# A change to a kernel

A Trainium2 kernel in raw Bass. Each change is traced through the code before it is run; then its result is given, and at the end why.

## The inputs

From the reference program:

~~~python
kernel_name = 'mk_vit_tower_d4_tok_img1024_r4_1d1927'
~~~

The reference program's inputs, by name, type and shape:

~~~text
x: float32 [16, 3, 96, 96]
L0_tok_cls_token: float32 [1, 1, 256]
L0_tok_cls_pos_embedding: float32 [1, 1, 256]
L0_tok_ln1_g: float32 [768]
L0_tok_ln1_b: float32 [768]
L0_tok_W: float32 [768, 256]
L0_tok_bias: float32 [256]
L0_tok_ln2_g: float32 [256]
L0_tok_ln2_b: float32 [256]
L0_attn_Wq: float32 [256, 256]
L0_attn_bq: float32 [256]
L0_attn_Wk: float32 [256, 256]
L0_attn_bk: float32 [256]
L0_attn_Wv: float32 [256, 256]
L0_attn_bv: float32 [256]
L0_attn_Wo: float32 [256, 256]
L0_attn_bo: float32 [256]
L0_attn_Weq: float32 [256, 256]
L0_attn_beq: float32 [256]
L0_attn_Wek: float32 [256, 256]
L0_attn_bek: float32 [256]
L0_attn_amp_w: float32 [16, 256]
L0_attn_amp_b: float32 [16]
L0_attn_ph_w: float32 [16, 256]
L0_attn_ph_b: float32 [16]
L0_attn_mix_w: float32 [16, 16, 16]
L0_attn_mix_b: float32 [16, 16]
L0_attn_ln_g: float32 [256]
L0_attn_ln_b: float32 [256]
L0_ffn_router_weight: float32 [16, 256]
L0_ffn_router_bias: float32 [16]
L0_ffn_gate_up_proj: float32 [16, 256, 512]
L0_ffn_gate_up_bias: float32 [16, 512]
L0_ffn_down_proj: float32 [16, 256, 256]
L0_ffn_down_bias: float32 [16, 256]
L1_attn_wq: float32 [2, 256, 128]
L1_attn_wk: float32 [2, 256, 128]
L1_attn_wv: float32 [2, 256, 128]
L1_attn_wo: float32 [2, 128, 256]
L1_ffn_Wr: float32 [256, 8]
L1_ffn_W1: float32 [8, 256, 352]
L1_ffn_W2: float32 [8, 256, 352]
L1_ffn_W3: float32 [8, 352, 256]
L2_attn_Wq: float32 [256, 256]
L2_attn_bq: float32 [256]
L2_attn_Wk: float32 [256, 256]
L2_attn_bk: float32 [256]
L2_attn_Wv: float32 [256, 256]
L2_attn_bv: float32 [256]
L2_attn_Wo: float32 [256, 256]
L2_attn_bo: float32 [256]
L2_ffn_w_ln1: float32 [256]
L2_ffn_w_ln2: float32 [256]
L2_ffn_W_kvd: float32 [256, 64]
L2_ffn_W_qd: float32 [256, 64]
L2_ffn_W_ku: float32 [64, 128]
L2_ffn_W_qu: float32 [64, 128]
L2_ffn_W_vu: float32 [64, 256]
L2_ffn_W_ropeq: float32 [64, 128]
L2_ffn_W_ropek: float32 [256, 128]
L2_ffn_W_o: float32 [256, 256]
L2_ffn_Wg_s: float32 [256, 256]
L2_ffn_Wu_s: float32 [256, 256]
L2_ffn_Wd_s: float32 [256, 256]
L2_ffn_Wg_r: float32 [7, 256, 256]
L2_ffn_Wu_r: float32 [7, 256, 256]
L2_ffn_Wd_r: float32 [7, 256, 256]
L2_ffn_W_router: float32 [256, 7]
L2_ffn_routing_bias: float32 [7]
L3_attn_in_proj_weight: float32 [768, 256]
L3_attn_in_proj_bias: float32 [768]
L3_attn_out_proj_weight: float32 [256, 256]
L3_attn_out_proj_bias: float32 [256]
L3_ffn_router_w: float32 [8, 256]
L3_ffn_w1: float32 [8, 256, 1024]
L3_ffn_w2: float32 [8, 1024, 256]
~~~

## The kernel

This version passes the check below. Parts that the changes do not touch are left out, as marked.

~~~python
from contextlib import ExitStack
import numpy as np
import concourse.bass as bass
from concourse import mybir
F32 = mybir.dt.float32
F32R = mybir.dt.float32r
U32 = mybir.dt.uint32
ALU = mybir.AluOpType
ACT = mybir.ActivationFunctionType
AX = mybir.AxisListType
P = 128
IMAGES, SEQ, D = 16, 37, 256
GRID, PATCH, CHANNELS = 6, 16, 3
PATCH_DIM = CHANNELS * PATCH * PATCH
TOKENS = IMAGES * SEQ
TILES = -(-TOKENS // P)
PADDED = TILES * P
LAST = TOKENS - (TILES - 1) * P
HALF = TOKENS // 2
Q_COLS = PADDED + 64
KT = D // P
PK = PATCH_DIM // P
HEADS, HD = 16, 16
HPT = P // HD
EPS = 1e-5
REP = 3
BLOCKS = -(-HEADS // REP)
PAIR = 64 + SEQ
L0_E, L0_TOP, L0_ALPHA, L0_LIMIT = 16, 4, 1.702, 7.0
L0_BIASES = 4
L1_E, L1_HID, L1_PAD = 8, 352, 384
# ... lines 32 to 38 stand in the diff
    for name, width in parts:
        out[name] = (at, width)
        at += width
    return out, at
# ... lines 43 to 52 left out
WEIGHT_FROM, WEIGHT_COLS = offsets([p for parts in WEIGHTS.values() for p in parts])
WEIGHT_AT, FIRST_COLS = offsets(WEIGHTS["tok"] + WEIGHTS["l0"])
# ... lines 55 to 57 left out
for layer in ("l1", "l3"):
    WEIGHT_AT.update({n: (FIRST_COLS + at, width) for n, (at, width) in offsets(WEIGHTS[layer])[0].items()})
WEIGHT_ROOM = FIRST_COLS + max(offsets(WEIGHTS[layer])[1] for layer in ("l1", "l3"))
COL_AT, COL_COLS = offsets([
    ("ln1_g", PK), ("ln1_b", PK), ("l0_bq", 2), ("l0_bk", 2), ("l0_beq", 2), ("l0_bek", 2), ("l0_bv", 2),
    ("l2_bq", 2), ("l2_bk", 2), ("w_ln1", 2), ("w_ln2", 2), ("l3_bq", 2), ("l3_bk", 2)])
ROW_AT, ROW_COLS = offsets([
    ("cls", D), ("cls_pos", D), ("tok_b", D), ("ln2_g", D), ("ln2_b", D), ("l0_bv", D), ("l0_bo", D),
    ("l0_ln_g", D), ("l0_ln_b", D), ("l0_mixb", 2 * D), ("l0_ampphb", 2 * HEADS), ("l0_rb", L0_E),
    ("l2_bv", D), ("l2_bo", D), ("mla_rb", 8), ("l3_bv", D), ("l3_bo", D)])
CONST_AT, CONST_COLS = offsets([
# ... lines 69 to 77 stand in the diff
    f = np.float32
    c = {}
    i128 = np.arange(P)
    c["ident"] = np.eye(P, dtype=f)
    c["ones"] = np.ones((P, P), f)
    c["before"] = (i128[:, None] < i128[None, :]).astype(f)
    c["headmask"] = (i128[:, None] // HD == np.arange(HPT)[None]).astype(f)
    c["headmask4"] = (i128[:, None] // HD % 4 == np.arange(4)[None]).astype(f)
    c["vmask37"] = (i128[:, None] // SEQ == np.arange(HEADS)[None] % REP).astype(f)
    c["vmask16"] = (i128[:, None] // HD == np.arange(HEADS)[None] % HPT).astype(f)
    q = np.where(i128 % 64 < SEQ, i128 % 64, 0)
    j = np.arange(SEQ)
# ... lines 90 to 112 left out
    omega = (f(1.0) / np.power(f(10000.0), np.arange(D // 4, dtype=f) / f(D // 4 - 1))).astype(f)
    yy, xx = np.meshgrid(np.arange(GRID), np.arange(GRID), indexing="ij")
    ya, xa = yy.reshape(-1, 1) * omega[None], xx.reshape(-1, 1) * omega[None]
    pe = np.concatenate([np.sin(xa), np.cos(xa), np.sin(ya), np.cos(ya)], 1).astype(f)
    rows = np.zeros((PADDED, D), f)
    patch, cls, valid = (np.zeros(PADDED, f) for _ in range(3))
    for b in range(IMAGES):
        rows[b * SEQ + 1:(b + 1) * SEQ] = pe
        patch[b * SEQ + 1:(b + 1) * SEQ] = 1
        cls[b * SEQ] = 1
    valid[:TOKENS] = 1
    c["pe"] = tiled(rows)
# ... lines 125 to 132 stand in the diff
    c["slot_no"] = np.tile(np.arange(1, 5, dtype=f)[None], (P, 1))
    c["tile_from"] = np.tile(np.arange(8, dtype=f)[None] * P, (P, 1))
    c["tile_no"] = np.tile(np.arange(40, dtype=f)[None], (P, 1))
# ... lines 136 to 142 stand in the diff
def tiled(rows):
    n = rows.shape[1]
    return np.ascontiguousarray(rows.reshape(-1, P, n).transpose(1, 0, 2)).reshape(P, -1)
def ordered(eng, sem, start=0):
    count = [0]
    def signal(ins):
        ins.then_inc(sem, 1)
        count[0] += 1
    def wait():
        eng.wait_ge(sem, start + count[0])
    def link(ins):
        signal(ins)
        wait()
    return link, signal, wait, count
def spread(ap, pattern, shape, **sizes):
    return ap.rearrange(pattern, **sizes).broadcast_to(shape)
def pipeline(eng, total, late, step, first=None):
# ... lines 160 to 169 left out
def build(nc, a, out):
    with ExitStack() as ctx:
        names = set()
        retired = []
        def sb(name, shape, dt=F32, where=ctx):
            return where.enter_context(nc.sbuf_tensor(name, shape, dt))
        def sem(name, where=None):
            assert name not in names
            names.add(name)
            if where is None:
                return ctx.enter_context(nc.semaphore(name))
            retired.append(nc.alloc_semaphore(name))
            return retired[-1]
# ... lines 183 to 186 left out
        ps = ctx.enter_context(nc.psum_tensor("ps", [P, 8, 512], F32))
# ... lines 188 to 191 left out
        h = sb("h", [P, TILES, D])
        xn = sb("xn", [P, TILES, D])
        x_fm = sb("x_fm", [P, KT, PADDED])
        v_dram = nc.dram_tensor("v_scratch", [PADDED, D], F32).ap()
        x_dram = nc.dram_tensor("x_scratch", [PADDED, D], F32).ap()
        y_dram = nc.dram_tensor("y_scratch", [PADDED * L3_TOP, D], F32).ap()
        def weight(name, k=KT):
            at, width = WEIGHT_AT[name]
            return w_sb[:, at:at + width].rearrange("p (k n) -> p k n", k=k)
        def col(name, i=0, n=1):
            at = COL_AT[name][0] + i
            return col_sb[:, at:at + n]
        def row(name, n=None):
            at, width = ROW_AT[name]
            return row_sb[:, at:at + (n or width)]
        def const(name):
            at, width = CONST_AT[name]
            return const_sb[:, at:at + width]
        ident = const("ident")
        loaded = {n: sem(f"loaded_{n}") for n in [*WEIGHTS, "cols", "tok_rows", "rows", "ident", "consts"]}
        norm = {n: sem(f"norm_{n}") for n in ("chain", "var", "rstd", "normed", "turned", "copied_a", "copied_v")}
# ... lines 213 to 216 left out
        def group_stats(dve, link, signal, wait, bufs, src, tiles, s_var, rms=False, parts=1):
# ... lines 218 to 223 left out
            wait()
            for t in range(t0, t1):
                signal(dve.bn_aggr(mv[:, t, :], stats[:, t, 0:parts, :]))
            wait()
# ... lines 228 to 238 left out
        def norm_parts(src, dst, rms=False, scale=None):
# ... lines 240 to 244 left out
            def vector(dve, ready=lambda dve, g: None):
                link, signal, wait, count = ordered(dve, norm["chain"], done["chain"])
# ... lines 247 to 259 left out
                for g, tiles in enumerate(GROUPS):
                    ready(dve, g)
                    group_stats(dve, link, signal, wait, bufs, src, tiles, norm["var"], rms)
# ... lines 263 to 306 left out
        def load(sp, layer):
            parts = WEIGHTS[layer]
            to, at = WEIGHT_AT[parts[0][0]][0], WEIGHT_FROM[parts[0][0]][0]
            width = sum(WEIGHT_FROM[parts[-1][0]]) - at
            sp.dma_start(w_sb[:, to:to + width], a["weights"][:, at:at + width]).then_inc(loaded[layer], 16)
        l0_width, l3_width = 3 * KT * D, 4096
        expert_w = sb("expert_w", [P, 2, 4096])
        s_w = [sem("expert_w0"), sem("expert_w1")]
# ... lines 315 to 318 left out
        def tokens():
            with ExitStack() as st:
# ... lines 321 to 324 left out
                s_pat = [sem(f"tok_pat{t}") for t in range(TILES)]
                s_chain, s_var, s_rstd, s_normed, s_turned, s_fm, s_fm_v, s_mm, s_fix, s_var2, s_rstd2, s_gain = (
                    sem(f"tok_{n}") for n in ("chain", "var", "rstd", "normed", "turned", "fm", "fm_v", "mm", "fix",
                                              "var2", "rstd2", "gain"))
                vector, gpsimd, tensor, scalar = norm_parts(h, xn)
                ACT_K = 4
                with nc.Block() as block:
# ... lines 332 to 407 left out
                    def _(dve):
                        link, signal, wait, count = ordered(dve, s_chain)
# ... lines 410 to 488 left out
        def placed_values(tag, where):
# ... lines 490 to 496 left out
            def place(sp, heads):
                src = v_dram[0:TOKENS, :].rearrange("(b j) (h d) -> j b h d", j=SEQ, h=HEADS)
                sp.wait_ge(s_clear, 2)
                for hd in heads:
                    at = hd % REP * SEQ
# ... lines 502 to 504 left out
        def attend(tag, placed, later, ctx_fm, q_fm, k_fm, eq_fm=None, ek_fm=None, mask=None, mask_op=None, scale=1.0):
            pairs = IMAGES // 2
# ... lines 507 to 512 left out
            v_bd, _, s_placed, _, place = placed
# ... lines 514 to 670 left out
        def project(tag, layer, jobs, v_terms, v_bias=None, v_tm=None, pads=(), between=None, prepare=None, then=None, split=None,
# ... lines 672 to 676 left out
            RING = 4
# ... lines 678 to 979 left out
                    sem(f"l1_{n}", st) for n in ("scores", "chain", "probs", "pt", "pfm", "av", "ctx",
                                                 "ct", "ctfm", "total"))
# ... lines 982 to 1272 left out
                sem(f"{tag}_r{n}", st) for n in ("mm", "chain", "raw", "exp", "fronts", "gates"))
# ... lines 1274 to 1371 left out
        def first_split(tag, mt, where, clipped=False):
# ... lines 1373 to 1388 left out
        def experts(tag, w_in, E, mt, gates, routing, split, clipped=False, down_b=None, residual=None, shared=None,
                    following=None):
# ... lines 1391 to 1682 left out
        def tiled_experts(tag, w_in, E, top, widths, router, bias=None, clipped=False, down_b=None, following=None):
            NT = (TOKENS * top + E * (P - 1)) // P
            RING, ROWS, YS = 4, 4, 3
            MT, H = len(widths), sum(widths)
# ... lines 1687 to 1696 left out
            with ExitStack() as st:
# ... lines 1698 to 1741 left out
                    sem(f"{tag}_r{n}", st) for n in ("mm", "chain", "raw", "exp", "tables", "zero", "chosen", "cnt",
                                                     "expert", "in", "marks", "hits", "sums", "rows", "to",
                                                     "xd"))
# ... lines 1745 to 1761 left out
                with nc.Block() as block:
# ... lines 1763 to 1781 left out
                    def _(pool):
# ... lines 1783 to 1791 left out
                        marks_5 = marks[:, :, :, :].rearrange("p (i t) c n -> p i t c n", i=top)
                        in_4 = in_tile[:, :, :].rearrange("p (i t) n -> p i t n", i=top)
# ... lines 1794 to 1815 left out
                    def _(pe):
# ... lines 1817 to 1824 left out
                        flat = chosen[:, :, :].rearrange("p t e -> p (t e)")
                        wide = (TILES + 1) * E
# ... lines 1827 to 1958 left out
                    def _(dve):
                        link, signal, wait, _ = ordered(dve, s_chain)
                        red3 = spread(red[:, :], "p (t o) -> p t o", [P, TILES, E], o=1)
                        score = lg[:, :, :]
                        signal(dve.tensor_scalar(spare[:, :], const("spare")[:, 0:NT], float(PADDED - NT * P), None,
                                                 ALU.add))
# ... lines 1965 to 1989 left out
                        valid = spread(const("valid"), "p (t o) -> p t o", [P, TILES, E], o=1)
                        def by_rank():
                            rank = ranks(tag, st, link, signal, dve, score, E)
# ... lines 1993 to 2005 left out
                        def by_limit():
                            for t in range(TILES):
                                signal(dve.max(best[:, t, :], score[:, t, :]))
                            wait()
                            limit = spread(best[:, :, top - 1], "p (t o) -> p t o", [P, TILES, E], o=1)
                            dve.wait_ge(s_zero, 3)
# ... lines 2012 to 2023 left out
                            dve.sem_inc(s_chosen, 1)
                            slot = running_sum()
                            wide = [P, top, TILES, E]
# ... lines 2027 to 2036 left out
                        dve.wait_ge(s_cnt, 1)
                        total = ps[:, 6, TILES * E:(TILES + 1) * E]
                        before = ps[:, 6, 0:TILES * E].rearrange("p (t e) -> p t e", t=TILES)
# ... lines 2040 to 2046 left out
                        signal(dve.tensor_scalar(past[:, :], ends[0:NT, :], const("spare")[0:NT, 0:1], None, ALU.is_le))
# ... lines 2048 to 2052 left out
                        dve.tensor_scalar(tile_e[:, :], number[:, :], float(E - 1), None, ALU.min).then_inc(s_expert, 1)
# ... lines 2054 to 2061 left out
                        shape = [P, top * TILES, NT]
                        dve.tensor_tensor(in_tile[:, :, :], spread(tile_of[:, :], "p (n o) -> p n o", shape, o=1),
                                          spread(const("tile_no")[:, 0:NT], "p (a n) -> p a n", shape, a=1),
                                          ALU.is_equal).then_inc(s_in, 1)
                        link(dve.scalar_tensor_tensor(out=row_of[:, :], in0=tile_of[:, :], scalar=-float(P),
                                                      in1=at[:, :], op0=ALU.mult, op1=ALU.add))
                        shape = [P, TILES, P]
                        for i in range(top):
                            own = row_of[:, i * TILES:(i + 1) * TILES]
                            dve.tensor_tensor(hits[:, i, :, :],
                                              spread(const("within")[:, 0:P], "p (a r) -> p a r", shape, a=1),
                                              spread(own, "p (t o) -> p t o", shape, o=1), ALU.is_equal)\
                                .then_inc(s_hits, 1)
                        raise_scores()
                        dve.wait_ge(s_sums, 1)
                        sums_ps = ps[:, 7, 0:2 * NT].rearrange("p (c n) -> p c n", c=2)
                        dve.tensor_copy(rows_u[:, :, 0], sums_ps[:, 0, :]).then_inc(s_rows, 1)
# ... lines 2079 to 2083 left out
                        dve.scalar_tensor_tensor(out=rows_u[:, :, 1], in0=sums[:, 0, :], scalar=float(NT * P - PADDED),
                                                 in1=to_row[:, :], op0=ALU.add, op1=ALU.add).then_inc(s_to, 1)
                        shares()
                        def between(n):
                            if n < len(pairs):
                                dve.tensor_scalar(diag[:, n, :], ident, share[:, n // TILES, n % TILES:n % TILES + 1], None,
                                                  ALU.mult).then_inc(s_diag, 1)
# ... lines 2091 to 2095 left out
                        for n in range(NT):
# ... lines 2097 to 2121 left out
                            for rows, c0, c1 in parts:
                                dve.tensor_tensor(hid[0:rows, n % 2, c0:c1], ps[0:rows, 1, c0:c1],
                                                  gate_sb[0:rows, n % 2, c0:c1], ALU.mult).then_inc(s_hid, 1)
# ... lines 2125 to 2127 left out
                        def ready(dve, g):
                            dve.wait_ge(s_sum, g + 1)
                            for t in range(*GROUPS[g]):
                                x = h[0:real[t], t, :]
                                signal(dve.tensor_tensor(x, ps[0:real[t], 4 + t // 2, (t % 2) * D:(t % 2 + 1) * D], x,
                                                         ALU.add))
# ... lines 2134 to 2185 stand in the diff
                        def fetch_expert(n):
                            w, s_here, _ = w_slot(n)
                            sp.dma_start(w[:, 0:width], a["l3_experts"][n, :, :]).then_inc(s_here, 16)
                        sp.dma_start(x_dram.rearrange("(t p) d -> p t d", p=P), xn[:, :, :]).then_inc(s_xd, 16)
                        for n in range(2, E):
# ... lines 2191 to 2207 stand in the diff
                        router = weight("l3_router")
                        for t in range(TILES):
                            for k in range(KT):
# ... lines 2211 to 2235 stand in the diff
                                w, s_here, value = w_slot(e)
                                pe.wait_ge(s_here, value)
                                pe.wait_ge(s_xfm, e + 1)
                                for j in range(MT // 2):
                                    if e >= 1:
# ... lines 2241 to 2260 stand in the diff
                                pe.wait_ge(s_yfm, 2 * e + 2)
                                if e >= 1:
                                    pe.wait_ge(s_ytm, e)
# ... lines 2264 to 2270 stand in the diff
                                w = w_slot(e)[0]
                                for m in range(KT):
                                    if e >= 1:
                                        pe.wait_ge(s_yfm, 2 * (e - 1) + m + 1)
# ... lines 2275 to 2291 stand in the diff
                        for e in range(E):
                            for j in range(MT // 2):
                                act.wait_ge(s_up, e * 4 + j + 1)
                                if e >= 2 and j == 0:
# ... lines 2296 to 2301 stand in the diff
                        dve.wait_ge(s_mm, 1)
# ... lines 2303 to 2369 stand in the diff
                                    dve.wait_ge(s_up, 4 * (n - 1))
                                dve.tensor_copy(xp_fm[:, n % 2, :, :].rearrange("p k c -> p (k c)"),
                                                ps[:, 0, 0:KT * CHUNK]).then_inc(s_xfm, 1)
                            if n >= 2:
                                e = n - 2
                                dve.wait_ge(s_yt, e + 1)
                                if e >= 2:
                                    dve.wait_ge(s_y[e % 2], 32 * (e // 2))
                                dve.tensor_copy(y_tm[:, e % 2, :, :].rearrange("p q d -> p (q d)"), ps[0:HCH, 7, :])\
                                    .then_inc(s_ytm, 1)
                            if 1 <= n <= E:
                                e = n - 1
                                for m in range(KT):
                                    dve.wait_ge(s_down, 2 * e + m + 1)
# ... lines 2384 to 2425 stand in the diff
            k_fm = sb("l0_k_fm", [P, KT, PADDED], where=st)
            placed = placed_values("l0a", st)
            with ExitStack() as st2:
                v_fm = sb("l0_v_fm", [P, KT, PADDED], where=st2)
# ... lines 2430 to 2439 left out
        at = WEIGHT_AT["l0_down_b"][0]
# ... lines 2441 to 2443 left out
        with ExitStack() as st:
# ... lines 2445 to 2449 left out
            v_img, s_vimg = sb("l1_v_img", [P, IMAGES, D], where=st), sem("l1_vimg", st)
# ... lines 2451 to 2621 left out
~~~

## The check

Each version is built for the chip and then run in the instruction-level simulator with its race detector on. The run must end, and the outputs must be finite and agree with the reference within bounds. A version can fail by a data race, a semaphore race, a deadlock, NaN or inf, wrong values, a read of memory that it has not written, or a refusal by the build. The simulator fills memory that was never written with NaN and refuses most reads of bytes that still belong to an earlier tile.

## Change 1, to the kernel above

~~~diff
--- before.py
+++ after.py
@@ -32,7 +32,7 @@
 L2_E = 8
 L3_E, L3_FF, L3_TOP = 8, 1024, 2
 CHUNK = TOKENS * L3_TOP // L3_E
-HCH = CHUNK // 2
+HCH = 80
 L3_GROUPS = -(-SEQ // 4)
 def offsets(parts):
     at, out = 0, {}
@@ -69,9 +69,9 @@
     ("ident", P), ("half", 2), ("minus_half", 2), ("ones", P), ("before", P), ("headmask", HPT), ("headmask4", 4), ("vmask37", HEADS), ("vmask16", HEADS),
     ("decay", SEQ), ("sparse", SEQ), ("causal", SEQ), ("cos1", SEQ), ("sin1", SEQ), ("cos2", SEQ),
     ("sin2", SEQ), ("pe", TILES * D), ("is_patch", TILES), ("is_cls", TILES), ("valid", TILES),
-    ("earlier16", 256), ("earlier8", 64), ("earlier7", 49), ("within", CHUNK), ("chunk_at", L3_E),
+    ("earlier8", 64), ("earlier7", 49), ("within", P),
     ("token_no", 2 * TILES), ("slot_no", 4), ("tile_from", 8), ("tile_no", 40), ("spare", 40), ("upto8", 64),
-    ("upto16", 256)])
+    ("upto16", 256), ("in_halves", 2 * HCH)])
 FIRST_CONST = CONST_AT["ones"][0]
 FIRST_ROW = ROW_AT["l0_bv"][0]
 def constants():
@@ -125,8 +125,8 @@
     for name, v in (("is_patch", patch), ("is_cls", cls), ("valid", valid)):
         c[name] = np.ascontiguousarray(v.reshape(TILES, P).T)
     c["half"], c["minus_half"] = np.full((P, 2), 0.5, f), np.full((P, 2), -0.5, f)
-    c["within"] = np.tile(np.arange(CHUNK, dtype=f)[None], (P, 1))
-    c["chunk_at"] = np.tile(np.arange(L3_E, dtype=f)[None] * CHUNK, (P, 1))
+    c["within"] = np.tile(np.arange(P, dtype=f)[None], (P, 1))
+    c["in_halves"] = np.tile(np.concatenate([np.arange(HCH), np.arange(CHUNK - HCH, CHUNK)]).astype(f)[None], (P, 1))
     numbers = np.ones((P, TILES, 2), f)
     numbers[:, :, 0] = np.arange(PADDED, dtype=f).reshape(TILES, P).T
     c["token_no"] = numbers
@@ -136,7 +136,7 @@
     c["spare"] = (np.arange(40)[None] * P + i128[:, None]).astype(f)
     for e in (16, 8):
         c[f"upto{e}"] = np.tile((np.arange(e)[None] <= np.arange(e)[:, None]).astype(f).reshape(1, -1), (P, 1))
-    for e in (16, 8, 7):
+    for e in (8, 7):
         lower = (np.arange(e)[None] < np.arange(e)[:, None]).astype(f)
         c[f"earlier{e}"] = np.tile(lower.reshape(1, -1), (P, 1))
     return np.concatenate([c[n].reshape(P, -1) for n in CONST_AT], 1).astype(f)
@@ -2134,52 +2134,67 @@
                             wait()
                         vector(dve, ready)
         def chunked_experts():
-            E = L3_E
+            E, top = L3_E, L3_TOP
             RING, ROWS = 4, 4
+            ROUND = float(3 * 2 ** 22)
             base = list(fetched)
             width = KT * L3_FF + L3_FF // P * D
             MT = L3_FF // P
+            HALVES = (0, CHUNK - HCH)
+            real = [P if t < TILES - 1 else LAST for t in range(TILES)]
+            pairs = [(i, t) for i in range(top) for t in range(TILES)]
             with ExitStack() as st:
                 lg = sb("l3_lg", [P, TILES, E], where=st)
-                cnt = sb("l3_cnt", [P, TILES, E], where=st)
-                pick = sb("l3_pick", [P, 2, TILES, E], where=st)
-                tmp = sb("l3_tmp", [P, TILES, E], where=st)
-                chosen = sb("l3_chosen", [P, TILES, E], where=st)
+                tables = sb("l3_tables", [P, 2, P], F32R, where=st)
+                chosen = sb("l3_chosen", [P, TILES + 1, E], F32R, where=st)
+                pick = sb("l3_pick", [P, top, TILES, E], where=st)
+                picked = sb("l3_picked", [P, top, TILES, E], where=st)
+                scores = sb("l3_scores", [P, top, TILES, E], where=st)
                 offs = sb("l3_offs", [P, E, E], where=st)
                 off = sb("l3_off", [P, E], where=st)
-                tot = sb("l3_tot", [P, E], where=st)
-                place = sb("l3_place", [P, 2, TILES], where=st)
-                place_in = sb("l3_place_in", [P, E, 2, TILES], where=st)
-                best = sb("l3_best", [P, 2, TILES], where=st)
-                share = sb("l3_share", [P, 2, TILES], where=st)
+                at_e = sb("l3_at_e", [P, TILES, E], where=st)
+                at, nearest, chunk_of, row_of = (sb(f"l3_{n}", [P, top * TILES], where=st)
+                                                 for n in ("at", "nearest", "chunk_of", "row_of"))
+                in_chunk = sb("l3_in_chunk", [P, top * TILES, E], where=st)
+                marks = sb("l3_marks", [P, top * TILES, 2, E], F32R, where=st)
+                hits = sb("l3_hits", [P, top, TILES, 2 * HCH], F32R, where=st)
+                tokens_at = sb("l3_tokens_at", [HCH, 2, E], where=st)
+                rows_u = sb("l3_rows_u", [HCH, 2, 2, E], U32, where=st)
+                best = sb("l3_best", [P, top, TILES], where=st)
+                share = sb("l3_share", [P, top, TILES], where=st)
+                diag = sb("l3_diag", [P, top * TILES, P], where=st)
                 more_w = sb("l3_more_w", [P, 2, 4096], where=st)
-                first_hit = sb("l3_first_hit", [P, TILES, CHUNK], where=st)
-                hits = sb("l3_hits", [P, 2, TILES, CHUNK], F32R, where=st)
-                token_no = sb("l3_token_no", [P, TILES, 2], F32R, where=st)
-                sums = sb("l3_sums", [HCH, 2, 2], where=st)
-                rows_f = sb("l3_rows_f", [HCH, 2, 2], where=st)
-                rows_u = sb("l3_rows_u", [HCH, E, 2, 2], U32, where=st)
                 xp_tm = sb("l3_xp_tm", [HCH, ROWS, 2, D], where=st)
                 xp_fm = sb("l3_xp_fm", [P, 2, KT, CHUNK], where=st)
                 hid = sb("l3_hid", [P, 2, MT, CHUNK], where=st)
                 y_fm = sb("l3_y_fm", [P, 2, KT, CHUNK], where=st)
                 y_tm = sb("l3_y_tm", [HCH, 2, 2, D], where=st)
-                back = sb("l3_back", [P, 2, TILES, D], where=st)
-                s_mm, s_chain, s_m, s_cnt, s_e, s_idx, s_xd, s_no, s_hits, s_sums, s_rows = (
-                    sem(f"l3r_{n}", st) for n in ("mm", "chain", "m", "cnt", "e", "idx", "xd", "no", "hits", "sums",
-                                                  "rows"))
+                back = sb("l3_back", [P, top, TILES, D], where=st)
+                s_mm, s_chain, s_tables, s_zero, s_chosen, s_cnt, s_in, s_marks, s_hits, s_sums, s_rows, s_to, s_xd, s_e, s_idx = (
+                    sem(f"l3r_{n}", st) for n in ("mm", "chain", "tables", "zero", "chosen", "cnt", "in", "marks", "hits",
+                                                  "sums", "rows", "to", "xd", "e", "idx"))
                 s_more = [sem(f"l3c_more{u}", st) for u in range(2)]
                 s_x = [sem(f"l3c_x{u}", st) for u in range(ROWS)]
                 s_y = [sem(f"l3c_y{u}", st) for u in range(2)]
                 s_xt, s_xfm, s_up, s_hid, s_down, s_yfm, s_yt, s_ytm = (
                     sem(f"l3c_{n}", st) for n in ("xt", "xfm", "up", "hid", "down", "yfm", "yt", "ytm"))
                 s_back = [sem(f"l3b_back{t}", st) for t in range(TILES)]
-                s_add, s_out = sem("l3b_add", st), sem("l3b_out", st)
+                s_diag, s_sum, s_add, s_out = (sem(f"l3b_{n}", st) for n in ("diag", "sum", "add", "out"))
                 def w_slot(n):
                     slot, turn = n % RING, n // RING
                     if slot < 2:
                         return expert_w[:, slot, :], s_w[slot], (base[slot] + turn + 1) * 16
                     return more_w[:, slot - 2, :], s_more[slot - 2], (turn + 1) * 16
+                def finish(eng, tiles):
+                    for u in range(2):
+                        eng.wait_ge(s_y[u], 32 * (E // 2))
+                    for t in tiles:
+                        eng.dma_start(back[0:real[t], :, t, :],
+                                      y_dram.rearrange("(i t p) d -> p i t d", i=top, p=P)[0:real[t], :, t, :])\
+                            .then_inc(s_back[t], 16)
+                    for t in tiles:
+                        eng.wait_ge(s_add, t + 1)
+                        eng.dma_start(out[t * P:t * P + real[t], :], h[0:real[t], t, :]).then_inc(s_out, 16)
                 with nc.Block() as block:
                     @block.sync
                     def _(sp):
@@ -2191,17 +2206,7 @@
                             if n >= RING:
                                 sp.wait_ge(s_down, 2 * (n - RING + 1))
                             fetch_expert(n)
-                        for u in range(2):
-                            sp.wait_ge(s_y[u], 32 * (E // 2))
-                        for t in range(TILES):
-                            rows = P if t < TILES - 1 else LAST
-                            sp.dma_start(back[0:rows, :, t, :],
-                                         y_dram.rearrange("(i t p) d -> p i t d", i=2, p=P)[0:rows, :, t, :])\
-                                .then_inc(s_back[t], 16)
-                        for t in range(TILES):
-                            rows = P if t < TILES - 1 else LAST
-                            sp.wait_ge(s_add, 2 * t + 2)
-                            sp.dma_start(out[t * P:t * P + rows, :], h[0:rows, t, :]).then_inc(s_out, 16)
+                        finish(sp, range(0, TILES, 2))
                         sp.wait_ge(s_out, 16 * TILES)
                     @block.tensor
                     def _(pe):
@@ -2211,25 +2216,25 @@
                                 mm = pe.matmul(ps[:, 0, t * E:(t + 1) * E], x_fm[:, k, t * P:(t + 1) * P],
                                                router[:, k, :], start=(k == 0), stop=(k == KT - 1))
                         mm.then_inc(s_mm, 1)
-                        pe.wait_ge(s_m, 1)
+                        pe.wait_ge(s_tables, 2)
+                        pe.wait_ge(s_zero, 1)
+                        pe.wait_ge(s_chosen, 1)
                         flat = chosen[:, :, :].rearrange("p t e -> p (t e)")
-                        for b, table in ((1, "before"), (2, "ones")):
-                            mm = pe.matmul(ps[:, b, 0:TILES * E], const(table), flat, start=True, stop=True)
+                        wide = (TILES + 1) * E
+                        pe.matmul(ps[:, 6, 0:wide], tables[:, 0, :], flat, start=True, stop=False)
+                        for j in range(1, TILES + 1):
+                            mm = pe.matmul(ps[:, 6, j * E:wide], tables[:, 1, :], flat[:, 0:wide - j * E],
+                                           start=False, stop=(j == TILES))
                         mm.then_inc(s_cnt, 1)
-                        pe.wait_ge(s_no, 1)
-                        def row_numbers(n):
-                            pe.wait_ge(s_hits, n + 1)
-                            for q in range(2):
-                                for t in range(TILES):
-                                    rows = P if t < TILES - 1 else LAST
-                                    mm = pe.matmul(ps[0:HCH, 0, 2 * q:2 * q + 2],
-                                                   hits[0:rows, n % 2, t, q * HCH:(q + 1) * HCH],
-                                                   token_no[0:rows, t, :], start=(t == 0), stop=(t == TILES - 1))
-                            mm.then_inc(s_sums, 1)
-                        for n in range(2):
-                            if n:
-                                pe.wait_ge(s_rows, n)
-                            row_numbers(n)
+                        pe.wait_ge(s_marks, 2)
+                        pe.wait_ge(s_hits, top)
+                        for q in range(2):
+                            for j, (i, t) in enumerate(pairs):
+                                mm = pe.matmul(ps[0:HCH, 7, q * 2 * E:(q + 1) * 2 * E],
+                                               hits[0:real[t], i, t, q * HCH:(q + 1) * HCH],
+                                               marks[0:real[t], j, :, :].rearrange("p c n -> p (c n)"),
+                                               start=(j == 0), stop=(j == len(pairs) - 1))
+                        mm.then_inc(s_sums, 1)
                         for n in range(E + 2):
                             if 1 <= n <= E:
                                 e = n - 1
@@ -2241,20 +2246,20 @@
                                         pe.wait_ge(s_hid, (e - 1) * 4 + j + 1)
                                     for i in range(2):
                                         for k in range(KT):
-                                            at = k * L3_FF + (2 * j + i) * P
+                                            at_w = k * L3_FF + (2 * j + i) * P
                                             mm = pe.matmul(ps[:, 1 + j, i * CHUNK:(i + 1) * CHUNK],
-                                                           w[:, at:at + P], xp_fm[:, e % 2, k, :],
+                                                           w[:, at_w:at_w + P], xp_fm[:, e % 2, k, :],
                                                            start=(k == 0), stop=(k == KT - 1))
                                     mm.then_inc(s_up, 1)
                             if n < E:
                                 pe.wait_ge(s_x[n % ROWS], 32 * (n // ROWS + 1))
-                                pe.wait_ge(s_rows, min(n + 2, E))
                                 if n >= 1:
                                     pe.wait_ge(s_xfm, n)
                                 for k in range(KT):
                                     for q in range(2):
-                                        mm = pe.transpose(ps[:, 0, k * CHUNK + q * HCH:k * CHUNK + (q + 1) * HCH],
-                                                          xp_tm[:, n % ROWS, q, k * P:(k + 1) * P], ident[0:HCH, 0:HCH])
+                                        c = k * CHUNK + HALVES[q]
+                                        mm = pe.transpose(ps[:, 0, c:c + HCH], xp_tm[:, n % ROWS, q, k * P:(k + 1) * P],
+                                                          ident[0:HCH, 0:HCH])
                                 mm.then_inc(s_xt, 1)
                             if n >= 2:
                                 e = n - 2
@@ -2264,7 +2269,7 @@
                                 for q in range(2):
                                     for m in range(KT):
                                         mm = pe.transpose(ps[0:HCH, 7, q * D + m * P:q * D + (m + 1) * P],
-                                                          y_fm[:, e % 2, m, q * HCH:(q + 1) * HCH], ident)
+                                                          y_fm[:, e % 2, m, HALVES[q]:HALVES[q] + HCH], ident)
                                 mm.then_inc(s_yt, 1)
                             if 1 <= n <= E:
                                 e = n - 1
@@ -2275,17 +2280,21 @@
                                     for k in range(MT):
                                         if m == 0 and k % 2 == 0:
                                             pe.wait_ge(s_hid, e * 4 + k // 2 + 1)
-                                        at = KT * L3_FF + k * D + m * P
-                                        mm = pe.matmul(ps[:, 5 + m, 0:CHUNK], w[:, at:at + P],
+                                        at_w = KT * L3_FF + k * D + m * P
+                                        mm = pe.matmul(ps[:, 5 + m, 0:CHUNK], w[:, at_w:at_w + P],
                                                        hid[:, e % 2, k, :], start=(k == 0), stop=(k == MT - 1))
                                     mm.then_inc(s_down, 1)
-                            if n + 2 < E:
-                                pe.wait_ge(s_xfm, n + 1)
-                                row_numbers(n + 2)
+                        pe.wait_ge(s_diag, len(pairs))
+                        for t in range(TILES):
+                            pe.wait_ge(s_back[t], 16)
+                            for i in range(top):
+                                mm = pe.matmul(ps[:, 1 + t, 0:D], diag[0:real[t], i * TILES + t, :],
+                                               back[0:real[t], i, t, :], start=(i == 0), stop=(i == top - 1))
+                            mm.then_inc(s_sum, 1)
                     @block.scalar
                     def _(act):
-                        act.activation(token_no[:, :, :].rearrange("p t i -> p (t i)"), const("token_no"), ACT.Copy)\
-                            .then_inc(s_no, 1)
+                        for i, table in enumerate(("before", "ones")):
+                            act.activation(tables[:, i, :], const(table), ACT.Copy).then_inc(s_tables, 1)
                         act.wait_ge(s_idx, 1)
                         act.activation(share[:, 1, :], share[:, 1, :], ACT.Exp).then_inc(s_e, 1)
                         act.preload_act_table(ACT.Gelu)
@@ -2296,6 +2305,7 @@
                                     act.wait_ge(s_down, 2 * (e - 1))
                                 act.activation(hid[:, e % 2, 2 * j:2 * j + 2, :].rearrange("p i c -> p (i c)"),
                                                ps[:, 1 + j, 0:2 * CHUNK], ACT.Gelu).then_inc(s_hid, 1)
+                        finish(act, range(1, TILES, 2))
                     @block.vector
                     def _(dve):
                         link, signal, wait, count = ordered(dve, s_chain)
@@ -2303,67 +2313,59 @@
                         link(dve.tensor_copy(lg[:, :, :], ps[:, 0, 0:TILES * E].rearrange("p (t e) -> p t e", t=TILES)))
                         rank = ranks("l3", st, link, signal, dve, lg[:, :, :], E)
                         valid = spread(const("valid"), "p (t o) -> p t o", [P, TILES, E], o=1)
-                        link(dve.tensor_scalar(chosen[:, :, :], rank[:, :, :], float(L3_TOP), None, ALU.is_lt))
-                        link(dve.tensor_tensor(chosen[:, :, :], chosen[:, :, :], valid, ALU.mult))
-                        dve.sem_inc(s_m, 1)
-                        for i in range(2):
-                            link(dve.tensor_scalar(pick[:, i, :, :], rank[:, :, :], float(i), None, ALU.is_equal))
-                            link(dve.tensor_tensor(tmp[:, :, :], pick[:, i, :, :], lg[:, :, :], ALU.mult))
-                            link(dve.tensor_reduce(best[:, i, :], tmp[:, :, :], AX.X, ALU.add))
+                        link(dve.scalar_tensor_tensor(out=chosen[:, 0:TILES, :], in0=rank[:, :, :], scalar=float(top),
+                                                      in1=valid, op0=ALU.is_lt, op1=ALU.mult))
+                        dve.sem_inc(s_chosen, 1)
+                        for i in range(top):
+                            signal(dve.tensor_scalar(pick[:, i, :, :], rank[:, :, :], float(i), None, ALU.is_equal))
+                        wait()
+                        link(dve.tensor_tensor(scores[:, :, :, :], pick[:, :, :, :],
+                                               spread(lg[:, :, :], "p (a t) e -> p a t e", [P, top, TILES, E], a=1),
+                                               ALU.mult))
+                        dve.wait_ge(s_cnt, 1)
+                        total = ps[:, 6, TILES * E:(TILES + 1) * E]
+                        before = ps[:, 6, 0:TILES * E].rearrange("p (t e) -> p t e", t=TILES)
+                        link(dve.tensor_tensor(offs[:, :, :], spread(total, "p (o e) -> p o e", [P, E, E], o=1),
+                                               const("earlier8").rearrange("p (e f) -> p e f", e=E), ALU.mult))
+                        link(dve.tensor_reduce(off[:, :], offs[:, :, :], AX.X, ALU.add))
+                        link(dve.tensor_tensor(at_e[:, :, :], before,
+                                               spread(off[:, :], "p (o e) -> p o e", [P, TILES, E], o=1), ALU.add))
+                        link(dve.tensor_tensor(picked[:, :, :, :], pick[:, :, :, :],
+                                               spread(at_e[:, :, :], "p (a t) e -> p a t e", [P, top, TILES, E], a=1),
+                                               ALU.mult))
+                        link(dve.tensor_reduce(at[:, :].rearrange("p (i t) -> p i t", i=top), picked[:, :, :, :], AX.X,
+                                               ALU.add))
+                        link(dve.tensor_scalar(nearest[:, :], at[:, :], 1.0 / CHUNK, 0.5 - 0.5 / CHUNK, ALU.mult,
+                                               ALU.subtract))
+                        link(dve.tensor_scalar(nearest[:, :], nearest[:, :], ROUND, None, ALU.add))
+                        link(dve.tensor_scalar(chunk_of[:, :], nearest[:, :], ROUND, None, ALU.subtract))
+                        shape = [P, top * TILES, E]
+                        dve.tensor_tensor(in_chunk[:, :, :], spread(chunk_of[:, :], "p (n o) -> p n o", shape, o=1),
+                                          spread(const("tile_no")[:, 0:E], "p (a n) -> p a n", shape, a=1),
+                                          ALU.is_equal).then_inc(s_in, 1)
+                        link(dve.scalar_tensor_tensor(out=row_of[:, :], in0=chunk_of[:, :], scalar=-float(CHUNK),
+                                                      in1=at[:, :], op0=ALU.mult, op1=ALU.add))
+                        shape = [P, TILES, 2 * HCH]
+                        for i in range(top):
+                            own = row_of[:, i * TILES:(i + 1) * TILES]
+                            dve.tensor_tensor(hits[:, i, :, :],
+                                              spread(const("in_halves"), "p (a r) -> p a r", shape, a=1),
+                                              spread(own, "p (t o) -> p t o", shape, o=1), ALU.is_equal)\
+                                .then_inc(s_hits, 1)
+                        link(dve.tensor_reduce(best[:, :, :], scores[:, :, :, :], AX.X, ALU.add))
                         link(dve.tensor_tensor(share[:, 1, :], best[:, 1, :], best[:, 0, :], ALU.subtract))
                         dve.sem_inc(s_idx, 1)
-                        dve.wait_ge(s_cnt, 1)
-                        link(dve.tensor_copy(cnt[:, :, :], ps[:, 1, 0:TILES * E].rearrange("p (t e) -> p t e", t=TILES)))
-                        link(dve.tensor_copy(tot[:, :], ps[:, 2, 0:E]))
-                        for t in range(1, TILES):
-                            link(dve.tensor_tensor(cnt[:, t, :], cnt[:, t, :], tot[:, :], ALU.add))
-                            link(dve.tensor_tensor(tot[:, :], ps[:, 2, t * E:(t + 1) * E], tot[:, :], ALU.add))
-                        link(dve.tensor_tensor(offs[:, :, :], spread(tot[:, :], "p (o e) -> p o e", [P, E, E], o=1),
-                                                     const("earlier8").rearrange("p (e f) -> p e f", e=E), ALU.mult))
-                        link(dve.tensor_reduce(off[:, :], offs[:, :, :], AX.X, ALU.add))
-                        link(dve.tensor_tensor(cnt[:, :, :], cnt[:, :, :],
-                                                     spread(off[:, :], "p (o e) -> p o e", [P, TILES, E], o=1), ALU.add))
-                        for i in range(2):
-                            link(dve.tensor_tensor(tmp[:, :, :], pick[:, i, :, :], cnt[:, :, :], ALU.mult))
-                            link(dve.tensor_reduce(place[:, i, :], tmp[:, :, :], AX.X, ALU.add))
-                        flat = place[:, :, :].rearrange("p i t -> p (i t)")
-                        link(dve.tensor_tensor(place_in[:, :, :, :].rearrange("p e i t -> p e (i t)"),
-                                               spread(flat, "p (a n) -> p a n", [P, E, 2 * TILES], a=1),
-                                               spread(const("chunk_at"), "p (e o) -> p e o", [P, E, 2 * TILES], o=1),
-                                               ALU.subtract))
-                        def find(n):
-                            if n >= 2:
-                                dve.wait_ge(s_sums, n - 1)
-                            for t in range(TILES):
-                                signal(dve.tensor_scalar(first_hit[:, t, :], const("within"), place_in[:, n, 0, t:t + 1],
-                                                         None, ALU.is_equal))
-                            wait()
-                            for t in range(TILES):
-                                signal(dve.scalar_tensor_tensor(out=hits[:, n % 2, t, :], in0=const("within"),
-                                                                scalar=place_in[:, n, 1, t:t + 1],
-                                                                in1=first_hit[:, t, :], op0=ALU.is_equal,
-                                                                op1=ALU.subtract))
-                            wait()
-                            dve.sem_inc(s_hits, 1)
-                        def rows_of_chunk(n):
-                            dve.wait_ge(s_sums, n + 1)
-                            link(dve.tensor_copy(sums[:, :, :].rearrange("p q i -> p (q i)"), ps[0:HCH, 0, 0:4]))
-                            link(dve.tensor_tensor(rows_f[:, 0, :], sums[:, :, 0], sums[:, :, 1], ALU.mult))
-                            link(dve.scalar_tensor_tensor(out=rows_f[:, 1, :], in0=sums[:, :, 1], scalar=PADDED / 2,
-                                                          in1=rows_f[:, 0, :], op0=ALU.mult, op1=ALU.add))
-                            link(dve.tensor_scalar(rows_f[:, 1, :], rows_f[:, 1, :], PADDED / 2, None, ALU.add))
-                            dve.tensor_copy(rows_u[:, n, :, :], rows_f[:, :, :]).then_inc(s_rows, 1)
-                        find(0)
-                        rows_of_chunk(0)
-                        find(1)
-                        rows_of_chunk(1)
+                        dve.wait_ge(s_sums, 1)
+                        sums_ps = ps[0:HCH, 7, 0:4 * E].rearrange("p (q c n) -> p q c n", q=2, c=2)
+                        dve.tensor_copy(rows_u[:, 0, :, :], sums_ps[:, :, 0, :]).then_inc(s_rows, 1)
+                        link(dve.tensor_copy(tokens_at[:, :, :], sums_ps[:, :, 0, :]))
+                        dve.scalar_tensor_tensor(out=rows_u[:, 1, :, :], in0=sums_ps[:, :, 1, :], scalar=float(PADDED),
+                                                 in1=tokens_at[:, :, :], op0=ALU.mult, op1=ALU.add).then_inc(s_to, 1)
                         dve.wait_ge(s_e, 1)
                         link(dve.tensor_scalar(share[:, 0, :], share[:, 1, :], 1.0, None, ALU.add))
                         link(dve.reciprocal(share[:, 0, :], share[:, 0, :]))
                         link(dve.tensor_tensor(share[:, 1, :], share[:, 1, :], share[:, 0, :], ALU.mult))
                         for n in range(E + 2):
-                            if n + 2 < E:
-                                find(n + 2)
                             if n < E:
                                 dve.wait_ge(s_xt, n + 1)
                                 if n >= 2:
@@ -2384,42 +2386,49 @@
                                     if e >= 2 and m == 0:
                                         dve.wait_ge(s_yt, e - 1)
                                     dve.tensor_copy(y_fm[:, e % 2, m, :], ps[:, 5 + m, 0:CHUNK]).then_inc(s_yfm, 1)
-                            if n + 2 < E:
-                                rows_of_chunk(n + 2)
+                            if 1 <= n <= TILES:
+                                for j in (2 * n - 2, 2 * n - 1):
+                                    i, t = pairs[j]
+                                    dve.tensor_scalar(diag[:, j, :], ident, share[:, i, t:t + 1], None, ALU.mult)\
+                                        .then_inc(s_diag, 1)
                         for t in range(TILES):
-                            rows = P if t < TILES - 1 else LAST
-                            dve.wait_ge(s_back[t], 16)
-                            for i in range(2):
-                                if i:
-                                    dve.wait_ge(s_add, 2 * t + 1)
-                                x = h[0:rows, t, :]
-                                dve.scalar_tensor_tensor(out=x, in0=back[0:rows, i, t, :],
-                                                         scalar=share[0:rows, i, t:t + 1], in1=x,
-                                                         op0=ALU.mult, op1=ALU.add).then_inc(s_add, 1)
+                            dve.wait_ge(s_sum, t + 1)
+                            x = h[0:real[t], t, :]
+                            dve.tensor_tensor(x, ps[0:real[t], 1 + t, 0:D], x, ALU.add).then_inc(s_add, 1)
                     @block.gpsimd
                     def _(pool):
+                        pool.memset(chosen[:, TILES, :].bitcast(F32), 0.0).then_inc(s_zero, 1)
+                        pool.wait_ge(s_in, 1)
+                        wide = [P, top, TILES, E]
+                        whose = spread(const("token_no").rearrange("p (t i) -> p t i", i=2)[:, :, 0],
+                                       "p (a t o) -> p a t o", wide, a=1, o=1)
+                        which = spread(const("tile_no")[:, 0:top], "p (i a o) -> p i a o", wide, a=1, o=1)
+                        marks_5 = marks[:, :, :, :].rearrange("p (i t) c n -> p i t c n", i=top)
+                        in_4 = in_chunk[:, :, :].rearrange("p (i t) n -> p i t n", i=top)
+                        for c, what in enumerate((whose, which)):
+                            pool.tensor_tensor(marks_5[:, :, :, c, :], in_4, what, ALU.mult).then_inc(s_marks, 1)
                         pool.wait_ge(s_xd, 16)
+                        pool.wait_ge(s_rows, 1)
                         def bring(n):
-                            pool.wait_ge(s_rows, n + 1)
-                            if n >= ROWS:
-                                pool.wait_ge(s_xt, n - ROWS + 1)
                             for q in range(2):
                                 pool.indirect_dma_start(
                                     xp_tm[:, n % ROWS, q, :], None, x_dram,
-                                    bass.IndirectOffsetOnAxis(ap=rows_u[:, n, 0, q:q + 1], axis=0))\
+                                    bass.IndirectOffsetOnAxis(ap=rows_u[:, 0, q, n:n + 1], axis=0))\
                                     .then_inc(s_x[n % ROWS], 16)
-                        bring(0)
-                        bring(1)
+                        for n in range(ROWS):
+                            bring(n)
+                        pool.wait_ge(s_to, 1)
                         for n in range(E + 2):
+                            if n + ROWS < E:
+                                pool.wait_ge(s_xt, n + 1)
+                                bring(n + ROWS)
                             if n >= 2:
                                 e = n - 2
                                 pool.wait_ge(s_ytm, e + 1)
                                 for q in range(2):
                                     pool.indirect_dma_start(
-                                        y_dram, bass.IndirectOffsetOnAxis(ap=rows_u[:, e, 1, q:q + 1], axis=0),
+                                        y_dram, bass.IndirectOffsetOnAxis(ap=rows_u[:, 1, q, e:e + 1], axis=0),
                                         y_tm[:, e % 2, q, :], None).then_inc(s_y[e % 2], 16)
-                            if n + 2 < E:
-                                bring(n + 2)
         tokens()
         with ExitStack() as st:
             q_fm, eq_fm, ek_fm = (sb(f"l0_{n}", [P, KT, Q_COLS], where=st) for n in ("q_fm", "eq_fm", "ek_fm"))
~~~

### Trace

1. The hunks in order.
- Constants: HCH goes from 74 to 80 while CHUNK stays 592*2/8 = 148. "earlier16" and "chunk_at" go, "within" shrinks to 128 columns, and "in_halves" of 160 columns arrives.
- Tiles: new `tables`, `picked`, `scores`, `at_e`, `marks`, `diag` and others; the per-chunk search tiles go. `finish` is added.
- Sync: output work is split with scalar by `finish`; semaphores `s_y`, `s_back`, `s_add`, `s_out`.
- Tensor: counts in bank 6, row sums in bank 7, overlapping transposes in banks 0 and 7, a final sum in banks 1 to 5.
- Scalar: `tables`, then `finish`.
- Vector: one index computation for all chunks, `diag`, final add.
- Gpsimd: zero block, `marks`, gathers four ahead, scatters.

2. Constants. TILES = 5, PADDED = 640, LAST = 80. `HALVES = (0, CHUNK - HCH)` is (0, 68). "in_halves" holds 0..79 and then 68..147, so places 68..79 stand in both halves. This matters in step 8. The names "earlier16" and "chunk_at" may have users in left-out lines, `ranks` among them; those lines are not shown. The visible use in `tiled_experts` is `const("within")[:, 0:P]`, which the new width serves.

3. Counts. The first matmul writes `ps[:, 6, 0:48]` with `start=True`. For j = 1 the ones-table adds `flat[:, 0:40]` to columns 8..47, for j = 3 24 columns to 24..47, for j = 5 columns 0..7 to 40..47. Block t then holds earlier places in its tile plus all earlier tiles; block 5 holds the totals, provided `chosen[:, 5, :]` is zero. Does someone write it first? `pool.memset(chosen[:, TILES, :].bitcast(F32), 0.0).then_inc(s_zero, 1)` does, and PE waits on `s_zero`, `s_tables` 2 and `s_chosen`. Every written column had its bit set by the first matmul, so the later ones add.

4. Index arithmetic. With at = 148c + r, `nearest` is c + r/148 - 0.4966, which lies from c - 0.4966 to c + 0.4966. ROUND = 1.5 * 2^23 has unit spacing in fp32, so add and subtract gives c; r = 0 and r = 147 both stay clear of a tie. `row_of` is then r. Each of these reads follows a `link`. `in_chunk` is not linked but only gpsimd reads it, after `s_in` 1. The `offs`, `at_e` and `rows_u` instructions each have one PSUM input, which the Trainium skill's PSUM page allows.

5. Row sums. `marks` has c = 0 the token number and c = 1 the pick number. For q = 0 ten matmuls accumulate into `ps[0:80, 7, 0:16]`, for q = 1 into columns 16..31; the q = 0 group has ended before the second start clears bits. K is `real[t]`, 80 for t = 4, so padded tokens contribute nothing. Exactly one pick matches a given chunk and place, so each sum is one token and one pick. DVE reads bank 7 after `s_sums` 1; `rows_u[:, 0]` is the token, `rows_u[:, 1]` is pick * 640 + token, at most 1231, inside 1280 rows. The view "(i t p) d" with i = 2 agrees.
   The first y transposes into bank 7 stand behind `s_yfm` 2, incremented by DVE instructions later than those reads.

6. Gather and deadlock. Four brings go out at once. Pool at n = 0 waits `s_xt` 1 and brings 4 into slot 0; PE at n = 4 waits `s_x[0]` 64. Pool at n = 3 waits `s_xt` 4, brings 7, then waits `s_ytm` 2. PE reaches transpose 3 with chunk 3 already brought and `s_xfm` 3, and DVE gives that at n = 2 before any wait on `s_y`. DVE's first wait on `s_y[0]` 32 is at n = 4; scatter 0 at pool n = 2 needs only `s_xt` 3 and `s_ytm` 1. At the end `s_y[u]` reaches 4 * 32 = 128, what `finish` asks. No cycle appears.

7. Overlapping transposes. `c = k * CHUNK + HALVES[q]` gives bank 0 columns 0..79, 68..147, 148..227, 216..295; all within 296. Does the overlap of columns 68..79 harm? Both writes are PE's, which land in issue order, and carry the same gathered tokens. On the way back, `y_fm[:, e % 2, m, HALVES[q]:HALVES[q] + HCH]` makes q = 0 rows 68..79 and q = 1 rows 0..11 the same values.

8. Scatter. For each e the loop `for q in range(2): pool.indirect_dma_start( y_dram, ... rows_u[:, 1, q, e:e + 1] ...)` issues two DMAs. For e = 0, q = 0 partitions 68..79 hold the destinations of places 68..79; q = 1 partitions 0..11 hold the same destinations. So 12 rows of 1 KiB in `y_dram` are named by both DMAs, in each of the eight chunks. Is anything between them? Only `pool.wait_ge(s_ytm, e + 1)` stands in the block, ahead of both; there is no wait on `s_y` between q = 0 and q = 1. In the code before, halves of 74 were disjoint, so the same missing wait touched no common bytes.
   Does the shared queue order them? The Trainium skill's DMA page says two DMAs through the same engine and queue are not ordered in their writes; only the completion semaphore orders them. So the two writes to those rows are unordered. Equal values mean the final rows are right in either order, so it would not appear as wrong values. The race is on addresses known only from `rows_u`.

9. Combination. `diag` is written for n = 1..5, pairs 0..9, giving `s_diag` 10. PE waits that and `s_back[t]`, then writes banks 1..5. Banks 1..4 were read by the Gelu, bank 5 by the `y_fm` copies; both precede the last scatter and hence `s_back`. DVE reads bank 1+t after `s_sum` t+1. For t = 4, K = 80 rows of `diag` and `back` are written rows. `h` is sent after `s_add` t+1; sync handles 0, 2, 4, scalar 1, 3, and `s_out` 80 is awaited once. Gate shares come from linked instructions and `s_e`.

10. Space. Added tiles are about 8.6 KB, removed about 3.7 KB, constants about 0.5 KB less; the total cannot be formed from the printed lines.

11. Weighing. Counting, rounding, bank reuse and waits close. One place stays open on the printed lines: the two scatters of a chunk write 12 common rows of `y_dram` with no wait between. It is present for every chunk on every schedule. What softens it is that the data are identical and that a detector would have to follow the indirect addresses and not take the queue as ordered. The forecast is a data race on `y_dram`, with a pass as the near alternative.

Verdict before the run: it fails with a data race (chance of passing: 45 in 100).

### Result

The version failed with a data race.

~~~text
RaceCondition: Single-core race (core 0)
WRITE(y_scratch) without proper synchronization with prior op WRITE(y_scratch) that updates l3c_y0 to 16, but this WRITE only waited on l3c_y0 >= 0 since its last clear or decrement (42 increments before that are not counted). Both are SDMA packets (numbered per (queue, engine) ring, over the whole run, in the order their producers registered them): prior is packet #116 on SWDGE queue 0 (qPoolDynamic) engine 13; current is packet #117 on SWDGE queue 0 (qPoolDynamic) engine 0: different SDMA engines of one queue, and nothing but a waited semaphore orders packets across engines. Remedy: wait the [cut]
Prior Instruction I-10051 :  PL DMACopy out=[dt.float32@y_scratch_set:[[256, 1280], [1, 256]]] in=[dt.float32@l3_y_tm_set:[[1024, 80], [1, 256]], dt.uint32@l3_rows_u_set+16:[[32, 80], [1, 1]], R[Pool_last_index_10049]] queue=qPoolDynamic mode=Copy oob_is_err=True cce_op=AluOpType.bypass single_packet=False ant_dge_precooked=False  update:S[l3c_y0]+=16
Current Instruction I-10054 :  PL DMACopy out=[dt.float32@y_scratch_set:[[256, 1280], [1, 256]]] in=[dt.float32@l3_y_tm_set+256:[[1024, 80], [1, 256]], dt.uint32@l3_rows_u_set+24:[[32, 80], [1, 1]], R[Pool_last_index_10052]] queue=qPoolDynamic mode=Copy oob_is_err=True cce_op=AluOpType.bypass single_packet=False ant_dge_precooked=False  update:S[l3c_y0]+=16
~~~

## Trying a fix

Step 8 found it: I-10051 (q = 0, `rows_u` +16) and I-10054 (q = 1, +24) are one chunk's scatters; packets #116 on engine 13 and #117 on engine 0 are unordered. The message is cut at its remedy. Dropping the duplicate rows leaves nothing needing a wait.

~~~diff
--- before.py
+++ after.py
@@ -2428,6 +2428,6 @@
                                 for q in range(2):
                                     pool.indirect_dma_start(
-                                        y_dram, bass.IndirectOffsetOnAxis(ap=rows_u[:, 1, q, e:e + 1], axis=0),
-                                        y_tm[:, e % 2, q, :], None).then_inc(s_y[e % 2], 16)
+                                        y_dram, bass.IndirectOffsetOnAxis(ap=rows_u[0:(HALVES[1], HCH)[q], 1, q, e:e + 1], axis=0),
+                                        y_tm[0:(HALVES[1], HCH)[q], e % 2, q, :], None).then_inc(s_y[e % 2], 16)
         tokens()
         with ExitStack() as st:
~~~

The first scatter now sends places 0 to 67 and the second 68 to 147, so all 148 rows are written once. Both still start at partition 0 and add 16, leaving every `s_y` count and the space unchanged. The gathers and transposes keep 80 rows. The remaining risk is a fault in the final combination or the split output, which the stopped run may not have reached; its waits trace cleanly, so a pass is likely. Chance of passing: 87 in 100.

The patched version passed the check.

The pass confirms that each of a chunk's 148 destinations written once leaves no race in the simulator; the patched version was not run on a chip. The patch cures the fault by removing the double writes, with no added wait. It gives up the 80-row size of the first scatter, now 68 rows. The gathers and transposes keep their overlap, whose doubled places land in separate `q` halves of one `xp_tm` slot, or in PSUM columns that PE writes in issue order.

## Why change 1 failed

The deciding rule, from the Trainium skill's DMA page and the message, is that one queue does not order DMA writes across engines; here a wait on the first scatter's completion semaphore would have ordered the two. Before the change, halves of 74 gave the two scatters of a chunk disjoint rows, so they needed no order.

On a chip (not run) both scatters of the failing version carry identical bytes, and `finish` waits for both `s_y` totals of 128, so by the code either order leaves the right rows: only the checker objects.

The trace in hindsight. The forecast was right. Step 8 decided it. Recounted and holding: CHUNK 148, 12 shared places, largest destination 1231, bank 0 columns up to 295, `s_y` totals of 128, and 8640 bytes of added tiles against 3744 removed. The result settles the doubts of step 11: the detector does follow the indirect addresses, it does not take the queue as ordered, and identical data do not excuse the pair. The names dropped from the constants in step 2 and the space total in step 10 rested on left-out lines; the build got past both. The trace named no second fault, and the patched version showed none.

To carry over. When a change makes two index ranges overlap so that each fills a fixed size, follow the shared entries to every DMA that writes by them: two DMAs that write the same destination bytes race unless the first is known complete before the second is issued, as by a completion wait between them, and the check holds to this even where their data are equal.
